# A change to a kernel

A Trainium2 kernel in raw Bass for eight cores. Each change is traced through the code before it is run; then its result is given, and at the end why.

## The inputs

From the reference program:

~~~python
kernel_name = 'mk_prb_d1_jaxref_1024_b3e958'
def setup_inputs(seed: int = 0):
    np.random.seed(seed)
    _w = jnp.asarray
    def _L0_attn_setup():
        import jax, jax.numpy as jnp
        import numpy as np
        EMBED_DIM = 1024
        NUM_HEADS = 16
        HEAD_DIM = EMBED_DIM // NUM_HEADS
        key = jax.random.key(seed)
        k1, k2, k3 = jax.random.split(key, 3)
        B, S, E = (2, 2048, EMBED_DIM)
        x = jax.random.normal(k1, (B, S, E), dtype=jnp.float32)
        w_qkv = jax.random.normal(k2, (3 * E, E), dtype=jnp.float32) * (1.0 / np.sqrt(E))
        w_out = jax.random.normal(k3, (E, E), dtype=jnp.float32) * (1.0 / np.sqrt(E))
        return {'x': x, 'w_qkv': w_qkv, 'w_out': w_out}
    _L0_attn_in = _L0_attn_setup()
    def _L0_ffn_setup():
        import jax, jax.numpy as jnp
        import numpy as np
        B, S, D, H, E, K = (4, 2048, 1024, 4096, 4, 2)
        key = jax.random.key(seed)
        ks = jax.random.split(key, 7)
        s1 = 1.0 / np.sqrt(D)
        s2 = 1.0 / np.sqrt(H)
        return {'x': jax.random.normal(ks[0], (B, S, D), jnp.float32), 'w1': jax.random.uniform(ks[1], (E, D, H), jnp.float32, -s1, s1), 'b1': jax.random.uniform(ks[2], (E, H), jnp.float32, -s1, s1), 'w2': jax.random.uniform(ks[3], (E, H, D), jnp.float32, -s2, s2), 'b2': jax.random.uniform(ks[4], (E, D), jnp.float32, -s2, s2), 'wr': jax.random.uniform(ks[5], (D, E), jnp.float32, -s1, s1), 'br': jax.random.uniform(ks[6], (E,), jnp.float32, -s1, s1)}
    _L0_ffn_in = _L0_ffn_setup()
    _d = {
        "L0_attn_x": _L0_attn_in["x"],
        "L0_attn_w_qkv": _L0_attn_in["w_qkv"],
        "L0_attn_w_out": _L0_attn_in["w_out"],
        "L0_ffn_w1": _L0_ffn_in["w1"],
        "L0_ffn_b1": _L0_ffn_in["b1"],
        "L0_ffn_w2": _L0_ffn_in["w2"],
        "L0_ffn_b2": _L0_ffn_in["b2"],
        "L0_ffn_wr": _L0_ffn_in["wr"],
        "L0_ffn_br": _L0_ffn_in["br"],
    }
    _x0 = _d["L0_attn_x"]
    _d["L0_attn_x"] = jax.random.normal(jax.random.fold_in(jax.random.key(seed), 1), (8, 2048, 1024), dtype=_x0.dtype)
    del _x0
    return _d
~~~

## The kernel

This version passes the check below. Parts that the changes do not touch are left out, as marked.

~~~python
import contextlib
import numpy as np
import concourse.bass as bass
import concourse.mybir as mybir
from concourse.bass_utils import run_bass_kernel_spmd
F32 = mybir.dt.float32
BF16 = mybir.dt.bfloat16
I32 = mybir.dt.int32
AF = mybir.ActivationFunctionType
ALU = mybir.AluOpType
AX = mybir.AxisListType
S = 2048
D = 1024
NE = 4
HID = 4096
NTS = 16
NDC = 8
NPAIR = 8
CAP = 1088
NT = 8
XS = 1152
NQT = 8
STEPS = [(hp, qt, s) for hp in range(NPAIR) for qt in range(NQT) for s in range(qt + 1)]
N_ST = len(STEPS)
PER_PAIR = N_ST // NPAIR
def is_last(i):
    return STEPS[i][2] == STEPS[i][1]
def is_first(i):
    return STEPS[i][2] == 0
def blocks_of(i):
    hp, qt, s = STEPS[i]
    return (2 * s, 256), (2 * s + 1, 128 if s == qt else 256)
def step_cost(i):
    return 0.9 if is_last(i) else 1.0
LAST_N = np.cumsum([is_last(i) for i in range(N_ST)]).tolist()
LOG_PIECES = [(ts, k) for ts in range(NTS) for k in range(NE)]
ROUTE = ("logits", "max", "cmp", "mask", "gate", "gate2", "gate3")
LATE = ("cum", "slot", "slot2", "high", "low", "scr", "B0", "B1", "B2", "B3", "B4",
        "A0a", "A0b", "A1a", "A1b", "A2a", "A2b", "A3a", "A3b")
N_LOG = 3 * len(LOG_PIECES) - 2
STEP_LATE = N_LOG + 11
NP = 6
P_MOVE = (198, 252)
I_GATHER = 234
def tile_groups():
    order = []
    for ts in range(NTS):
        order.append(("v", 0, ts))
        if ts % 4 == 3:
            order += [("k", 0, ts // 4), ("q", 0, ts // 4)]
    n_front = len(order)
    size = {"k": 8, "q": 8, "v": 8, "o": 8, "rank": 1, "list": 16, "x": 4}
    due, free = {}, {}
    for hp in range(1, NPAIR):
        for tt in range(4):
            due[("k", hp, tt)] = PER_PAIR * hp + tt * (2 * tt + 1) + 2 * tt
            due[("q", hp, tt)] = PER_PAIR * hp + tt * (2 * tt + 1)
            free[("k", hp, tt)] = free[("q", hp, tt)] = PER_PAIR * (hp - 1) - 2
    for ts in range(NTS):
        n = ts // 2
        due[("v", 1, ts)] = 4 * PER_PAIR + n * (n + 1) // 2 + n + 4
        free[("v", 1, ts)] = 0
    todo = sorted(due, key=lambda g: (due[g], g[0], g[2]))
    total = 8 * len(todo) + 72
    all_ = sum(step_cost(k) for k in range(N_ST))
    done, at, soon, now = {}, [None, 0], [], [0]
    n_qk, n_a, n_b, n_c = [[0] * (N_ST // 2 + 1) for _ in range(4)]
    def pull(n):
        got, end = 0, False
        while n > 0 and not end:
            if at[0] is None:
                ready = [x for x in todo if free[x] <= now[0]]
                if soon and not (ready and due[ready[0]] <= now[0] + 9):
                    g = soon.pop(0)
                else:
                    if not ready:
                        break
                    g = ready[0]
                    todo.remove(g)
                at[0], at[1] = g, 0
                order.append(g)
            at[1] += 1
            n, got = n - 1, got + 1
            if at[1] == size[at[0][0]]:
                done[at[0]] = now[0]
                at[0] = None
                end = True
        return got, end
    def need(step):
        late = [g for g in todo if due[g] <= step]
        left = size[at[0][0]] - at[1] if at[0] else 0
        return 8 * len(late) + left if late or at[0] and due.get(at[0], 999) <= step else 0
    pops, cum, n_list = 0, 0.0, 0
    for j in range(N_ST // 2 + 1):
        i = 2 * j
        now[0] = i
        while need(i + 3):
            got, _ = pull(1)
            n_qk[j] += got
            pops += got
        cum += sum(step_cost(k) for k in (i, i + 1) if k < N_ST)
        if i == N_LOG + 6:
            soon.append(("rank",))
            pops -= 1
        if i >= STEP_LATE + len(LATE) and n_list < NE:
            soon.append(("list", n_list))
            n_list += 1
            pops -= 16
        for b in range(3):
            if i == I_GATHER + 8 * b + 10:
                soon += [("x", t, half) for t in range(3 * b, 3 * b + 3) for half in range(2)]
                pops -= 24
        for k in (i - 8, i - 7):
            if k >= 7 * PER_PAIR and is_last(k) and STEPS[k][1] % 2 == 1:
                q = STEPS[k][1] // 2
                for ts in range(4 * q, 4 * q + 4):
                    for half in range(2):
                        todo.append(("o", ts, half))
                        due[todo[-1]], free[todo[-1]] = 999, 0
        want = max(0, int(round(total * min(1.0, cum / all_))) - pops, need(i + 7))
        if i >= 2 and is_first(i - 2) and not is_last(i - 2):
            n_a[j], _ = pull(want)
        elif i >= 2 and is_last(i - 2) or soon and soon[0][0] == "x" and at[0] is None:
            n_b[j], _ = pull(want)
        n_c[j], _ = pull(max(want - n_a[j] - n_b[j], 4 if soon and soon[0][0] == "x" else 0))
        pops += n_a[j] + n_b[j] + n_c[j]
    n_loop = len(order)
    todo += [("o", ts, half) for ts in range(NTS) for half in range(2)
             if ("o", ts, half) not in done and ("o", ts, half) not in todo and ("o", ts, half) != at[0]]
    for g in todo:
        free[g] = 0
    while todo or at[0]:
        pull(1)
    return order, size, n_front, n_loop, n_qk, n_a, n_b, n_c, done
ORDER, SIZE, N_FRONT, N_LOOP, N_QK, N_A, N_B, N_C, DONE_AT = tile_groups()
PLACE = {g: n for n, g in enumerate(ORDER)}
def kq_done(hp):
    gs = [(x, hp, tt) for x in "kq" for tt in range(4)]
    return max(DONE_AT.get(g, -2) for g in gs) + 2, max(PLACE[g] for g in gs)
BANK = {g: (0, 1, 5, 6)[n % 4] if n < N_FRONT else 0 if n < N_LOOP else (2, 3, 4, 0)[(n - N_LOOP) % 4]
        for n, g in enumerate(ORDER)}
def on_act(g):
    return g[0] == "v" and g[1] == 0 or g[0] == "o" and g[2] == 1 and PLACE[g] >= N_LOOP
def before_in_bank(n):
    same = [p for p in range(n) if BANK[ORDER[p]] == BANK[ORDER[n]]]
    return same[-1] if same else -1
EV_ACT = np.cumsum([on_act(g) for g in ORDER]).tolist()
EV_DVE = np.cumsum([not on_act(g) for g in ORDER]).tolist()
def finished(start, n):
    out, pos = [], 0
    for g in ORDER[N_FRONT:]:
        pos += SIZE[g[0]]
        if start < pos <= start + n:
            out.append(g)
    return out, start + n
def rows_done(j):
    start = sum(N_QK[:j]) + sum(N_A[:j]) + sum(N_B[:j]) + sum(N_C[:j])
    out, _ = finished(start, N_QK[j] + N_A[j] + N_B[j] + N_C[j])
    return [g[1] for g in out if g[0] == "o" and g[2] == 1]
def build_nc():
    nc = bass.Bass("TRN2", target_bir_lowering=False)
    x_h = nc.dram_tensor("x", [S, D], F32, kind="ExternalInput")
    wqk_h = nc.dram_tensor("wqk", [NPAIR, 128, 2048], F32, kind="ExternalInput")
    wv_h = nc.dram_tensor("wv", [2, 128, 4096], F32, kind="ExternalInput")
    wo_h = nc.dram_tensor("wo", [128, 8192], F32, kind="ExternalInput")
    w1_h = nc.dram_tensor("w1", [NE, D, HID], F32, kind="ExternalInput")
    b1_h = nc.dram_tensor("b1t", [128, 128], F32, kind="ExternalInput")
    w2_h = nc.dram_tensor("w2", [NE, HID, D], F32, kind="ExternalInput")
    b2_h = nc.dram_tensor("b2", [NE, D], F32, kind="ExternalInput")
    wr_h = nc.dram_tensor("wrt", [NE, D], F32, kind="ExternalInput")
    br_h = nc.dram_tensor("br", [NE], F32, kind="ExternalInput")
    y_h = nc.dram_tensor("y", [S, D], F32, kind="ExternalOutput")
    xn_h = nc.dram_tensor("xn_tm", [S, D], BF16, kind="Internal")
    crow_h = nc.dram_tensor("crow", [NE, D], F32, kind="Internal")
    y2 = y_h.ap().rearrange("n (h d) -> (n h) d", h=2)
    base = (nc.sbuf_base + 31) // 32 * 32
    def at(name, shape, dt, off):
        return nc.alloc_sbuf_tensor_at(name, shape, dt, offset=base + off)
    top = [0]
    def small(name, shape, dt=F32):
        size = 2 if dt == BF16 else 4
        for s in shape[1:]:
            size *= s
        t = at(name, shape, dt, top[0])
        top[0] += (size + 31) // 32 * 32
        return t
# ... lines 187 to 227 left out
    high = small("high", [128, 64])
    low = small("low", [128, 64])
# ... lines 230 to 241 left out
    SMALL = 10304
# ... lines 243 to 245 left out
    o_g = o_v + 49152
    o_qk = o_g + 8192
# ... lines 248 to 269 left out
    i128 = at("i128", [128, 128], I32, o_xg + 16384)
    amat = [at(f"amat{e}", [128, 2048], BF16, o_wv + 4096 * e) for e in range(NE)]
    bmat = at("bmat", [128, 5120], BF16, o_xg)
    scr = at("scr", [128, 1024], F32, o_xg + 10240)
    lst = at("lst", [128, 320], F32, o_xg + 14336)
    NXT = 12
    xt = [at(f"xt{t}", [128, 1024], F32, o) for t, o in
          enumerate([o_cat + 4096 * t for t in range(8)] + [o_p + 4096 * t for t in range(4)])]
    xnb = [at(f"xnb{i}", [128, 1024], BF16, (o_g if i < 4 else o_qk) + 2048 * i) for i in range(8)]
    xl = [at(f"xl{i}", [128, 1024], F32, o) for i, o in
          enumerate((o_g, o_g + 4096, o_cat + 24576, o_cat + 28672))]
    xr = [at(f"xr{i}", [128, 1024], F32, o) for i, o in enumerate((o_wp, o_wp + 4096, o_g, o_g + 4096))]
    w1b = [at(f"w1b{i}", [128, 4096], BF16, o_xn + 8192 * i) for i in range(4)]
    h_sb = at("h_sb", [128, 16 * CAP], BF16, o_v)
    b2bc = at("b2bc", [128, 1024], F32, o_v + 34816)
    cbc = at("cbc", [128, 1024], F32, o_v + 34816 + 4096)
    cful = at("cful", [128, 1024], F32, o_v + 34816 + 8192)
    yh = at("yh", [128, 512], F32, o_v + 34816 + 12288)
    cp = at("cp", [128, 512], F32, o_p + 16384)
    w2b = [at(f"w2b{i}", [128, 4096], BF16, o_qk + 8192 * i) for i in range(4)]
    yacc = at("yacc", [128, NT * 1024], F32, o_cat)
    xg = [at("xg0", [128, 8 * XS], BF16, o_xg), at("xg1", [128, 8 * XS], BF16, o_wv)]
    xstA = [at(f"xstA{i}", [128, 1024], BF16, o_g + 2048 * i) for i in range(3)]
    NB = 7
    xstB = [at(f"xstB{i}", [128, 1024], BF16, o_wv + 18432 + 2048 * i if i < 3 else o_g + 2048 * (i - 3))
            for i in range(NB)]
    assert o_xg + 18432 <= nc.sbuf_top - base, (o_xg + 18432, nc.sbuf_top - base)
    SC = [nc.alloc_psum_tensor(f"SC{i}", [128, 1024], F32) for i in range(3)]
    PC = nc.alloc_psum_tensor("PC", [128, 512], F32)
    PF = nc.alloc_psum_tensor("PF", [128, 512], F32)
    ACC = PC
    FB = [PF[:], PC[:], SC[0][:, 0:512], SC[0][:, 512:1024], SC[1][:, 0:512],
          SC[2][:, 0:512], SC[2][:, 512:1024]]
    PH = [SC[2][:, 0:512], SC[2][:, 512:1024], PC[:], PF[:]]
    PY = [SC[0][:], SC[1][:]]
    ctx = contextlib.ExitStack()
    def sem(name):
        return ctx.enter_context(nc.semaphore(name))
    s_con, s_b1, s_br, s_wr = sem("consts"), sem("b1"), sem("br"), sem("wr")
    s_x, s_xl = [sem(f"x{t}") for t in range(NXT)], [sem(f"xl{b}") for b in range(4)]
    s_wva, s_wv, s_wq, s_wo = sem("wv0a"), [sem("wv0"), sem("wv1")], [sem("wq0"), sem("wq1")], sem("wo")
    s_mv, s_r = sem("mean_var"), sem("rstd")
    s_xnb, s_xs, s_tin = sem("xnb_made"), [sem(f"xn_stored{b}") for b in range(8)], sem("xn_transposed")
    s_tea = sem("xn_evicted")
    s_g, s_gev, s_gea = sem("group_done"), sem("group_evicted_dve"), sem("group_evicted_act")
    s_lx = sem("logits_of_tile")
    s_qk, s_exp, s_msk, s_av = sem("scores"), sem("exp"), sem("masked"), sem("values")
    s_nb, s_ln, s_rcp, s_cat = sem("acc_copied"), sem("log_sum"), sem("inv_sum"), sem("cat_made")
    s_dif, s_ex, s_msk2, s_lists = sem("gate_dif"), sem("gate_exp"), sem("mask2_made"), sem("list_operands")
    s_idx, s_hp, s_hps, s_hidx = sem("idx_made"), sem("half_made"), sem("half_shifted"), sem("half_idx_made")
    s_xy, s_y0 = sem("x_in_y"), [sem(f"y0_{b}") for b in range(4)]
    s_ga, s_xz = [sem(f"gathA{t}") for t in range(3)], sem("xg_zeroed")
    s_gb, s_tr, s_xe = [sem(f"gathB{t}") for t in range(NB)], sem("rows_transposed"), sem("rows_evicted")
    s_w1, s_w2 = [sem(f"w1_{b}") for b in range(4)], [sem(f"w2_{b}") for b in range(4)]
    s_b2, s_cp, s_crow, s_cbc = sem("b2_row"), sem("cp_made"), sem("crow_stored"), sem("cbc_read")
    s_cful, s_yhf, s_yf = sem("cful_made"), sem("yh_final"), sem("y_final")
    s_h, s_gelu, s_py, s_pye = sem("h_done"), sem("gelu"), sem("py_done"), sem("py_evicted")
    s_sc, s_sch, s_scc = sem("scat"), sem("scat_half"), sem("scat_const")
    mv3 = mv[:].rearrange("p (t c) -> p t c", c=2)
    def v_pair(half, ts):
        return bass.AP(v_sb, ts * 1536 + half * 768, [[NTS * 1536, 128], [192, 4], [128, 2], [1, 64]])
    def p_of(i):
        if i % NP < 4:
            return p_fix[i % NP]
        return p_mov[sum(i >= m for m in P_MOVE)][i % NP - 4]
    class Stage:
        def __init__(self, slot0, chunks, half):
            self.slot0, self.chunks, self.half = slot0, chunks, half
            self.n = len(chunks)
            self.at = [sum(chunks[:k]) for k in range(self.n)]
            self.py = {}
            for step in range(8):
                for t in (["h"] if half else []) + list(range(NT)):
                    self.py[(step, t)] = len(self.py)
        def tile_q(self, e_, t):
            return e_ * 16 + self.slot0 // 128 + t
    main = Stage(0, (364, 364, 360), True)
    rest = Stage(1024, (512, 512), False)
    MAIN_PY = len(main.py)
# ... lines 349 to 351 left out
    def rows_before(first, e_):
        return 9 * (e_ - 1) if first else 27 + 8 * e_
    def turned(f, e_, u, hc):
        t = {1: 0, 2: 1, 3: 2, 4: 3, 5: 4, 6: 5, 7: 6, 12: 7, 13: 8}.get(hc, 9) if u else 9
        return t if e_ < NE - 1 and t < (9 if f else 8) else None
    def sp_b2(s, e_):
        s.dma_start(b2bc[:], bass.AP(b2_h, e_ * D, [[0, 128], [1, D]])).then_inc(s_b2, 16)
    def sp_crow(s, e_):
        s.wait_ge(s_cp, e_ + 1)
        for k in range(2):
            s.dma_start(bass.AP(crow_h, e_ * D + k * 512, [[512, 1], [1, 512]]),
                        cp[64 * k + 63:64 * k + 64, :]).then_inc(s_crow, 16)
        s.wait_ge(s_crow, 32 * (e_ + 1))
        s.dma_start(cbc[:], bass.AP(crow_h, e_ * D, [[0, 128], [1, D]])).then_inc(s_cbc, 16)
    def sp_ffn(s, st):
        f = st.half
        for e_ in range(NE):
            if f:
                sp_crow(s, e_)
                if e_ < NE - 1:
                    s.wait_ge(s_cful, e_ + 1)
                    sp_b2(s, e_ + 1)
            else:
                if e_ > 0:
                    s.wait_ge(s_pye, PY0[f] + st.py[(2 * e_ - 1, NT - 1)] + 1)
                s.dma_start(cbc[:], bass.AP(crow_h, e_ * D, [[0, 128], [1, D]])).then_inc(s_cbc, 16)
    def sp_prog(s):
        for ts in range(NTS):
# ... lines 380 to 389 left out
        for b in range(8):
            s.wait_ge(s_xs[b], 32)
        for ts in range(NTS):
            if ts >= 4:
                s.wait_ge(s_lx, ts - 3)
            s.dma_start(xl[ts % 4][:], x_h.ap()[ts * 128:(ts + 1) * 128, :]).then_inc(s_xl[ts % 4], 16)
        for ts in range(NTS):
            s.wait_ge(s_av, N_LOG + 2 * ts)
            s.dma_start(y_h.ap()[ts * 128:(ts + 1) * 128, :], x_h.ap()[ts * 128:(ts + 1) * 128, :]).then_inc(s_xy, 16)
        s.wait_ge(s_hp, 1)
# ... lines 400 to 407 left out
    def pool_wqk(g, hp):
        g.dma_start(wp[hp % 2][:], wqk_h.ap()[hp]).then_inc(s_wq[hp % 2], 16)
    def pool_wv(g, i):
        g.dma_start(wv[i][:], wv_h.ap()[i]).then_inc(s_wv[i], 16)
    def pool_w1(g, step, b):
        e_, u = divmod(step, 2)
        g.dma_start(w1b[b][:].rearrange("p (dc hh) -> p dc hh", hh=512),
                    w1_h.ap()[e_, :, u * 2048 + b * 512:u * 2048 + (b + 1) * 512]
                    .rearrange("(dc p) hh -> p dc hh", p=128)).then_inc(s_w1[b], 16)
    def pool_w2(g, step, b):
        e_, u = divmod(step, 2)
        r0 = u * 2048 + b * 512
        g.dma_start(w2b[b][:].rearrange("p (hc d2) -> p hc d2", d2=1024),
                    w2_h.ap()[e_, r0:r0 + 512, :].rearrange("(hc p) d2 -> p hc d2", p=128)).then_inc(s_w2[b], 16)
    def pool_gather(g, q, buf, sem_):
        g.indirect_dma_start(buf[:], None, xn_h.ap(), bass.IndirectOffsetOnAxis(idx_sb[:, q:q + 1], 0)
                             ).then_inc(sem_, 16)
    def pool_expert_rows(g, st, e_, ts):
        for t in ts:
            m = rows_before(st.half, e_) + t
            if m >= NB:
                g.wait_ge(s_tr, m - NB + 1)
            pool_gather(g, st.tile_q(e_, t), xstB[m % NB], s_gb[m % NB])
    def pool_scatter(g, q, src, sem_):
        g.indirect_dma_start(y_h.ap(), bass.IndirectOffsetOnAxis(idx_sb[:, q:q + 1], 0), src, None,
                             compute_op=ALU.add).then_inc(sem_, 16)
    def pool_const(g, e_, t):
        q = e_ * 16 + 8 + t
        if t == 0:
            g.indirect_dma_start(y_h.ap(), bass.IndirectOffsetOnAxis(uidx[:, q:q + 1], 0), cful[0:64, :],
                                 None, compute_op=ALU.add).then_inc(s_scc, 16)
        else:
            pool_scatter(g, q, cful[:], s_scc)
# ... lines 441 to 486 left out
    def pool_cat(g, m):
        hp, q = divmod(m, 4)
        g.wait_ge(s_rcp, m + 1)
        o = hp * S + q * 512
        g.tensor_tensor(cat[0:64, o:o + 512], nb[m % 2][0:64, 0:512], rcp[0:64, :], ALU.mult)
        g.tensor_tensor(cat[64:128, o:o + 512], nb[m % 2][64:128, 512:1024], rcp[64:128, :], ALU.mult).then_inc(s_cat)
        g.wait_ge(s_cat, m + 1)
    def pool_add_y(g, ts):
        for half in range(2):
            gr = ("o", ts, half)
            g.wait_ge(s_gea if on_act(gr) else s_gev, (EV_ACT if on_act(gr) else EV_DVE)[PLACE[gr]])
        g.dma_start(y_h.ap()[ts * 128:(ts + 1) * 128, :], xr[ts % 4][:], accum_op=ALU.add
                    ).then_inc(s_y0[ts % 4], 16)
    def pool_prog(g):
# ... lines 501 to 537 left out
                        pattern=[[1, 4], [-1, 4]], channel_multiplier=0)
        g.affine_select(out=tri_bf[:], in_=tri_bf[:], compare_op=ALU.is_ge, fill=0.0,
                        base=0, pattern=[[1, 128]], channel_multiplier=-1).then_inc(s_con)
        for ts in range(NTS):
            if ts == 12:
                pool_wqk(g, 1)
                pool_wv(g, 1)
            g.wait_ge(s_xnb, ts + 1)
            g.dma_start(xn_h.ap()[ts * 128:(ts + 1) * 128, :], xnb[ts % 8][:]).then_inc(s_xs[ts % 8], 16)
        rows = 0
        for i in range(N_ST):
            for k in (i - 7, i - 8):
                if 0 <= k and is_last(k) and STEPS[k][1] % 2 == 1 and k + (8 if STEPS[k][1] == 1 else 7) == i:
                    pool_cat(g, LAST_N[k] // 2 - 1)
            for hp in range(NPAIR - 2):
                if i == kq_done(hp)[0]:
                    g.wait_ge(s_g, kq_done(hp)[1] + 1)
                    pool_wqk(g, hp + 2)
            if i == I_GATHER:
                g.wait_ge(s_idx, 1)
                g.dma_start(wo[:], wo_h.ap()).then_inc(s_wo, 16)
            if i >= I_GATHER and (i - I_GATHER) % 8 == 0 and rows < 9:
                if rows:
                    g.wait_ge(s_g, PLACE[("x", rows - 1, 1)] + 1)
                for t in range(rows, rows + 3):
                    pool_gather(g, t, xstA[t % 3], s_ga[t % 3])
                rows += 3
                for k in range(3):
                    g.wait_ge(s_ga[k], 16 * (rows // 3))
            if i == kq_done(7)[0]:
                g.wait_ge(s_g, kq_done(7)[1] + 1)
                for b in range(4):
                    pool_w1(g, 0, b)
                g.wait_ge(s_xy, 16 * NTS)
            if i % 2 == 0 and i > kq_done(7)[0]:
                for ts in rows_done(i // 2 - 1):
                    pool_add_y(g, ts)
        for j in (N_ST // 2 - 1, N_ST // 2):
            for ts in rows_done(j):
                pool_add_y(g, ts)
        pool_cat(g, 31)
        added = [ts for j in range(N_ST // 2 + 1) for ts in rows_done(j)]
        for ts in range(len(added), NTS):
            if ts == max(12, len(added)):
                g.wait_ge(s_cat, 32)
                for b in range(4):
                    pool_w2(g, 0, b)
            pool_add_y(g, ts)
        g.wait_ge(s_hidx, 1)
        pool_ffn(g, main)
        with g.If(g.value_load(nmxi[0:1, 0:1]) > CAP - 1):
            pool_ffn(g, rest)
    cursor = [0, 0]
    def pe_group_mm(t, n):
        while n > 0:
            place, dc = cursor
            gr = ORDER[place]
            kind, b = gr[0], BANK[gr]
            if dc == 0:
                prev = before_in_bank(place)
                if prev >= 0:
                    t.wait_ge(s_gea if on_act(ORDER[prev]) else s_gev,
                              (EV_ACT if on_act(ORDER[prev]) else EV_DVE)[prev])
                if kind in "kq":
                    hp, tt = gr[1:]
                    t.wait_ge(s_wq[hp % 2], 16 * (hp // 2 + 1))
                    t.wait_ge(s_tea, 4 * tt + 4)
                if kind == "v":
                    half, ts = gr[1:]
                    t.wait_ge(s_wv[half] if half else s_wva, 16)
                    t.wait_ge(s_tea, ts + 1)
                if kind == "o":
                    t.wait_ge(s_wo, 16)
                    t.wait_ge(s_cat, 28 + gr[1] // 4 + 1)
                if kind == "x":
                    t.wait_ge(s_ga[gr[1] % 3], 16 * (gr[1] // 3 + 1))
                if kind == "rank":
                    t.wait_ge(s_msk2, 1)
                if kind == "list":
                    t.wait_ge(s_lists, gr[1] + 1)
            if kind == "rank":
                t.matmul(FB[0][:, 0:64], tri[:], mask2[:], start=True, stop=True)
                t.matmul(FB[0][:, 64:128], onesq[:], mask2[:], start=True, stop=True).then_inc(s_g)
            elif kind == "x":
                ch = gr[2] * 4 + dc
                m = t.matmul(FB[b][:, dc * 128:(dc + 1) * 128], xstA[gr[1] % 3][:, ch * 128:(ch + 1) * 128],
                             identb[:], start=True, stop=True)
                if dc == 3:
                    m.then_inc(s_g)
            elif kind == "list":
                e_, ts = gr[1], dc
                m = t.matmul(FB[b][:, 0:80], amat[e_][:, ts * 128:(ts + 1) * 128],
                             bmat[:, (ts * 4 + e_) * 80:(ts * 4 + e_ + 1) * 80], start=(ts == 0), stop=(ts == NTS - 1))
                if ts == NTS - 1:
                    m.then_inc(s_g)
            else:
                if kind == "v":
                    half, ts = gr[1:]
                    if (half, ts, dc) == (0, 0, 4):
                        t.wait_ge(s_wv[0], 16)
                    lhs = xn_fm[:, dc * S + ts * 128:dc * S + (ts + 1) * 128]
                    rhs = wv[half][:, dc * 512:(dc + 1) * 512]
                elif kind == "o":
                    ts, half = gr[1:]
                    lhs = cat[:, dc * S + ts * 128:dc * S + (ts + 1) * 128]
                    rhs = wo[:, dc * 1024 + half * 512:dc * 1024 + (half + 1) * 512]
                else:
                    hp, tt = gr[1:]
# ... lines 646 to 649 left out
                if dc == NDC - 1:
                    m.then_inc(s_g)
            cursor[1] += 1
            if cursor[1] == SIZE[kind]:
                cursor[0], cursor[1] = place + 1, 0
            n -= 1
    def pe_xn(t, ts):
        tb = SC[ts % 2]
        t.wait_ge(s_xnb, ts + 1)
        if ts >= 2:
            t.wait_ge(s_tea, ts - 1)
        for dc in range(NDC):
            m = t.matmul(tb[:, dc * 128:(dc + 1) * 128], xnb[ts % 8][:, dc * 128:(dc + 1) * 128],
                         identb[:], start=True, stop=True)
        m.then_inc(s_tin)
    def pe_scores(t, i):
# ... lines 666 to 670 left out
        else:
            for b in (5, 6):
                prev = max(p for p in range(N_FRONT) if BANK[ORDER[p]] == b)
                t.wait_ge(s_gea if on_act(ORDER[prev]) else s_gev,
                          (EV_ACT if on_act(ORDER[prev]) else EV_DVE)[prev])
        if is_first(i) or s % 2 == 0:
            t.wait_ge(s_gev, max(EV_DVE[PLACE[("k", hp, (2 * s + 1) // 4)]], EV_DVE[PLACE[("q", hp, qt // 2)]]))
        for u, (kb, n) in enumerate(blocks_of(i)):
            for h in range(2):
                m = t.matmul(SC[i % 3][:, h * 512 + u * 256:h * 512 + u * 256 + n],
                             k_sb[hp % 2][h * 64:h * 64 + 64, kb * 128:(kb + 1) * 128],
                             q_sb[hp % 2][h * 64:h * 64 + 64, (qt + 1) * 256 - n:(qt + 1) * 256],
                             start=True, stop=True)
        m.then_inc(s_qk)
    def pe_values(t, i):
        hp, qt, s = STEPS[i]
# ... lines 687 to 691 left out
        if on_act(g):
            t.wait_ge(s_gea, EV_ACT[PLACE[g]])
        else:
            t.wait_ge(s_gev, EV_DVE[PLACE[g]])
        if i == 0:
            prev = max(p for p in range(N_FRONT) if BANK[ORDER[p]] == 1)
            t.wait_ge(s_gea if on_act(ORDER[prev]) else s_gev,
                      (EV_ACT if on_act(ORDER[prev]) else EV_DVE)[prev])
        elif is_first(i):
# ... lines 701 to 719 left out
        for dc in range(NDC):
# ... lines 721 to 723 left out
    def pe_ffn(t, st):
# ... lines 725 to 728 left out
        for step in range(8):
            e_, u = divmod(step, 2)
            if u == 0 and f:
                t.wait_ge(s_xz, e_ + 1)
            elif u == 0:
                t.wait_ge(s_xe, rows_before(f, e_) + 8)
            for hc in range(16):
# ... lines 736 to 741 left out
                for k in range(n):
# ... lines 743 to 747 left out
                    elif i == 3:
                        last = max(p for p in range(len(ORDER)) if BANK[ORDER[p]] == 0)
                        t.wait_ge(s_gea if on_act(ORDER[last]) else s_gev,
                                  (EV_ACT if on_act(ORDER[last]) else EV_DVE)[last])
                    elif i == 2:
# ... lines 753 to 791 left out
        for ts in range(NTS):
# ... lines 793 to 820 left out
    def act_v_out(a, ts):
        gr = ("v", 0, ts)
        a.wait_ge(s_g, PLACE[gr] + 1)
        a.activation(v_pair(0, ts), FB[BANK[gr]].rearrange("p (a h c) -> p a h c", h=2, c=64),
                     AF.Identity).then_inc(s_gea)
    def act_o_out(a, gr):
        ts = gr[1]
        a.wait_ge(s_g, PLACE[gr] + 1)
        if ts >= 4:
            a.wait_ge(s_y0[ts % 4], 16 * (ts // 4))
        a.activation(xr[ts % 4][:, 512:1024], FB[BANK[gr]], AF.Identity).then_inc(s_gea)
    def act_xn_out(a, ts):
        a.wait_ge(s_tin, ts + 1)
        a.activation(bass.AP(xn_fm, ts * 128, [[NDC * S, 128], [S, NDC], [1, 128]]),
                     SC[ts % 2][:, 0:1024].rearrange("p (c t) -> p c t", t=128), AF.Identity).then_inc(s_tea)
    def act_rstd(a, ts):
        a.wait_ge(s_mv, ts + 1)
        a.activation(std_a[:, ts:ts + 1], mv3[:, ts:ts + 1, 1], AF.Ln, bias=ceps[:, 0:1])
        a.drain()
        a.activation(r_a[:, ts:ts + 1], std_a[:, ts:ts + 1], AF.Exp, scale=-0.5).then_inc(s_r)
    def act_exp(a, i):
        a.wait_ge(s_qk, i + 1)
        if i >= NP:
            a.wait_ge(s_av, i - NP + 1)
        if i == P_MOVE[0] + 4:
            a.wait_ge(s_lx, NTS)
        n = 384 if is_last(i) else 512
        a.activation(p_of(i)[:].rearrange("p (h c) -> p h c", h=2)[:, :, 0:n],
                     SC[i % 3][:].rearrange("p (h c) -> p h c", h=2)[:, :, 0:n],
                     AF.Exp, bias=cneg8[:, 0:1], scale=0.125).then_inc(s_exp)
    def act_log(a, m, h):
        b = nb[m % 2]
        if h == 0:
            a.wait_ge(s_nb, 2 * m + 2)
            if m >= 1:
                a.wait_ge(s_cat, m)
            a.activation(rcp[0:64, :], b[64:128, 0:512], AF.Ln)
        else:
            a.activation(rcp[64:128, :], b[0:64, 512:1024], AF.Ln).then_inc(s_ln)
    def act_inverse(a, m):
        a.wait_ge(s_ln, m + 1)
        a.activation(rcp[:], rcp[:], AF.Exp, scale=-1.0).then_inc(s_rcp)
    def act_sums(a, i):
        for d in range(4, 8):
            k = i - d
            if 0 <= k < N_ST and is_last(k) and STEPS[k][1] % 2 == 1:
                m = LAST_N[k] // 2 - 1
                at_ = {1: (5, 6, 7), 7: (4, 4, 5)}.get(STEPS[k][1], (4, 5, 6))
                if d == at_[0]:
                    act_log(a, m, 0)
                if d == at_[1]:
                    act_log(a, m, 1)
                if d == at_[2]:
                    act_inverse(a, m)
# ... lines 875 to 887 left out
    def act_prog(a):
# ... lines 889 to 891 left out
                act_rstd(a, m)
            if 1 <= m < NTS + 1:
                act_xn_out(a, m - 1)
            if m >= 3:
                act_v_out(a, m - 3)
        act_exp(a, 0)
        for i in range(N_ST):
            if i + 1 < N_ST:
                act_exp(a, i + 1)
            if i == N_LOG + 2:
                a.wait_ge(s_dif, 1)
                a.activation(exa[:], g2a[:], AF.Exp).then_inc(s_ex)
            act_sums(a, i)
        for i in range(N_ST, N_ST + 7):
            act_sums(a, i)
        for gr in ORDER[N_LOOP:]:
            if on_act(gr):
                act_o_out(a, gr)
        a.wait_ge(s_b1, 16)
# ... lines 911 to 918 left out
    cmpb4 = cmpb[:].rearrange("p (t e j) -> p t e j", e=4, j=4)
    def dve_logit(v, ts, k):
        v.drain()
        if k == 0:
            v.wait_ge(s_xl[ts % 4], 16 * (ts // 4 + 1))
        m = v.scalar_tensor_tensor(junk[:], xl[ts % 4][:], mv[:, 2 * ts:2 * ts + 1], wr_bc[:, k * 1024:(k + 1) * 1024],
                                   ALU.subtract, ALU.mult, accum_out=lraw[:, ts * 4 + k:ts * 4 + k + 1])
        if k == NE - 1:
            m.then_inc(s_lx)
    def dve_route(v, what):
# ... lines 929 to 977 left out
        if what == "slot":
            v.tensor_copy(nef[:], cumA[:, 60:64])
            v.tensor_tensor(cumB[:], cumA[:], totf[:], ALU.subtract)
            v.drain()
            v.tensor_reduce(nmxf[:], nef[:], AX.X, ALU.max)
            v.tensor_tensor(spf[:], spf[:], cumB[:], ALU.add)
            v.drain()
            v.tensor_copy(nmxi[:], nmxf[:])
        if what == "slot2":
            v.tensor_tensor(unf[:].rearrange("p (ts k) -> p ts k", k=4), bass.AP(tid_f, 0, [[16, 128], [1, 16], [0, 4]]),
                            bass.AP(nef, 0, [[4, 128], [0, 16], [1, 4]]), ALU.add)
# ... lines 989 to 991 left out
            v.tensor_tensor(spf[:], spf[:], unf[:], ALU.subtract)
            v.drain()
            v.tensor_tensor(spf[:], spf[:], mask2[:], ALU.mult)
            v.drain()
            v.tensor_tensor(posf[:], spf[:], unf[:], ALU.add)
        scr3 = scr[:].rearrange("p (q k) -> p q k", k=16)
        if what == "high":
            v.tensor_tensor(scr3, bass.AP(posf, 0, [[64, 128], [1, 64], [0, 16]]),
                            bass.AP(thr16, 0, [[16, 128], [0, 64], [1, 16]]), ALU.is_ge)
            v.drain()
            v.tensor_reduce(high[:], scr3, AX.X, ALU.add)
        if what == "low":
            v.scalar_tensor_tensor(low[:], high[:], -128.0, posf[:], ALU.mult, ALU.add)
        if what == "scr":
            v.tensor_tensor(scr3, bass.AP(high, 0, [[64, 128], [1, 64], [0, 16]]),
                            bass.AP(iota16, 0, [[16, 128], [0, 64], [1, 16]]), ALU.is_equal)
        b3 = bmat[:].rearrange("p (q c k) -> p q c k", c=5, k=16)
        if what == "B0":
            v.tensor_scalar_mul(b3[:, :, 0, :], scr3, tid_f[:, 0:1])
        if what == "B1":
            v.tensor_tensor(bass.AP(bmat, 16, [[5120, 128], [320, 16], [80, 4], [1, 16]]),
                            scr[:].rearrange("p (t e k) -> p t e k", e=4, k=16),
                            bass.AP(iota16, 0, [[16, 128], [1, 16], [0, 4], [0, 16]]), ALU.mult)
        if what in ("B2", "B3", "B4"):
            c = int(what[1]) - 2
            g = (g1, g2, g3)[c]
            v.tensor_tensor(b3[:, :, 2 + c, :], scr3, bass.AP(g, 0, [[64, 128], [1, 64], [0, 16]]), ALU.mult)
        if what[0] == "A":
            e_, t0 = int(what[1]), 8 * (what[2] == "b")
            if what == "A0a":
                v.wait_ge(s_av, P_MOVE[0])
            m = v.tensor_tensor(amat[e_][:, t0 * 128:(t0 + 8) * 128].rearrange("p (t j) -> p t j", j=128),
                                bass.AP(low, e_ + 4 * t0, [[64, 128], [4, 8], [0, 128]]),
# ... lines 1025 to 1041 left out
    def dve_half_lists(v):
        g3d = gate_sb[:].rearrange("p (e k) -> p e k", e=NE)
        v.tensor_scalar(not63[:], last63[:], -1.0, 1.0, ALU.mult, ALU.add)
        v.wait_ge(s_hps, 32)
        v.drain()
        v.tensor_scalar(hidx[:], hpf[:, 0:4], 2.0, upper[:, 0:1], ALU.mult, ALU.add).then_inc(s_hidx)
        v.tensor_scalar(hgate[:], hpf[:, 4:8], last63[:, 0:1], not63[:, 0:1], ALU.mult, ALU.add)
        v.tensor_scalar(g3d[:, :, 8], g3d[:, :, 8], from63[:, 0:1], None, ALU.mult)
        v.drain()
        v.tensor_scalar(homg[:], hgate[:], -1.0, 1.0, ALU.mult, ALU.add)
    def dve_group_out(v, gr):
        if on_act(gr):
            return
        v.wait_ge(s_g, PLACE[gr] + 1)
        bank = FB[BANK[gr]]
        if gr[0] in "kq":
            hp, tt = gr[1:]
            dst = (q_sb if gr[0] == "q" else k_sb)[hp % 2]
            v.tensor_copy(dst[:, tt * 512:(tt + 1) * 512], bank).then_inc(s_gev)
        elif gr[0] == "v":
            half, ts = gr[1:]
            v.tensor_copy(v_pair(half, ts), bank.rearrange("p (a h c) -> p a h c", h=2, c=64)).then_inc(s_gev)
        elif gr[0] == "o":
            ts, half = gr[1:]
            if ts >= 4:
                v.wait_ge(s_y0[ts % 4], 16 * (ts // 4))
            v.tensor_copy(xr[ts % 4][:, half * 512:(half + 1) * 512], bank).then_inc(s_gev)
# ... lines 1069 to 1071 left out
        elif gr[0] == "rank":
            v.tensor_copy(spf[:], FB[0][:, 0:64])
            v.tensor_copy(totf[:], FB[0][:, 64:128]).then_inc(s_gev)
        else:
            v.tensor_copy(lst[:, gr[1] * 80:(gr[1] + 1) * 80], bank[:, 0:80]).then_inc(s_gev)
            if PLACE[gr] == max(PLACE[("list", e_)] for e_ in range(NE)):
                dve_lists(v)
    def dve_mask(v, i):
        v.wait_ge(s_exp, i + 1)
        d = p_of(i)[:].rearrange("p (b c) -> p b c", b=4)[:, :, 0:128]
        v.tensor_tensor(d, d, bass.AP(tri_bf, 0, [[128, 128], [0, 4], [1, 128]]), ALU.mult).then_inc(s_msk)
    def dve_acc(v, i):
        n = LAST_N[i] - 1
        m, half = divmod(n, 2)
        if m >= 2:
            v.wait_ge(s_cat, m - 1)
        v.wait_ge(s_av, i + 1)
        v.tensor_copy(bass.AP(nb[m % 2], half * 256, [[1024, 128], [512, 2], [1, 256]]),
                      ACC[:].rearrange("p (h c) -> p h c", h=2)).then_inc(s_nb)
# ... lines 1091 to 1113 left out
    def dve_const(v, e_):
        v.wait_ge(s_cbc, 16 * (e_ + 1))
        v.wait_ge(s_scc, 16 * 8 * e_)
        v.tensor_tensor(cful[:], cbc[:], b2bc[:], ALU.add).then_inc(s_cful)
        for k in range(2):
            m = v.scalar_tensor_tensor(yh[64 * k:64 * k + 64, :], cbc[64 * k:64 * k + 64, 512 * k:512 * k + 512],
                                       homg[64 * k:64 * k + 64, e_:e_ + 1], yh[64 * k:64 * k + 64, :],
                                       ALU.mult, ALU.add)
        m.then_inc(s_yhf)
# ... lines 1123 to 1164 left out
    def dve_zero(v, e_):
        v.drain()
        v.memset(bass.AP(xg[e_ % 2], CAP - 1, [[8 * XS, 128], [XS, 8], [1, 1]]), 0.0).then_inc(s_xz)
    def dve_turned(v, f, e_, tile):
        m = rows_before(f, e_) + tile
        v.wait_ge(s_tr, m + 1)
        v.tensor_copy(bass.AP(xg[e_ % 2], tile * 128, [[8 * XS, 128], [XS, 8], [1, 128]]),
                      PY[m % 2].rearrange("p (c t) -> p c t", t=128)).then_inc(s_xe)
    def dve_item(v, i):
        if i % 3 == 0 and i // 3 < len(LOG_PIECES):
            dve_logit(v, *LOG_PIECES[i // 3])
        if N_LOG <= i < N_LOG + len(ROUTE):
            dve_route(v, ROUTE[i - N_LOG])
        if STEP_LATE <= i < STEP_LATE + len(LATE):
            dve_route(v, LATE[i - STEP_LATE])
    def dve_prog(v):
        front = ORDER[:N_FRONT]
        for m in range(NTS + 1):
            if m < NTS:
                v.wait_ge(s_x[m % NXT], 16 * (m // NXT + 1))
                for h in range(2):
                    v.bn_stats(bst[:, (m % 4) * 12 + h * 6:(m % 4) * 12 + h * 6 + 6],
                               xt[m % NXT][:, h * 512:(h + 1) * 512])
                v.drain()
                v.bn_aggr(mv[:, 2 * m:2 * m + 2],
                          bst[:, (m % 4) * 12:(m % 4) * 12 + 12].rearrange("p (h c) -> p h c", c=6)).then_inc(s_mv)
            if m >= 1:
                ts = m - 1
                v.wait_ge(s_r, ts + 1)
                if ts >= 8:
                    v.wait_ge(s_tin, ts - 7)
                    v.wait_ge(s_xs[ts % 8], 16)
                v.tensor_scalar(xnb[ts % 8][:], xt[ts % NXT][:], mv[:, 2 * ts:2 * ts + 1], r_a[:, ts:ts + 1],
                                ALU.subtract, ALU.mult).then_inc(s_xnb)
# ... lines 1199 to 1213 left out
        for j in range(N_ST // 2 + 1):
            i = 2 * j
            out, pos = finished(pos, N_QK[j] + N_A[j])
            for gr in out:
                dve_group_out(v, gr)
            if j and is_last(i - 2):
                dve_acc(v, i - 2)
            if i < N_ST and is_last(i):
                dve_mask(v, i)
            out, pos = finished(pos, N_B[j])
            for gr in out:
                dve_group_out(v, gr)
            if j and is_last(i - 1):
                dve_acc(v, i - 1)
            out, pos = finished(pos, N_C[j])
            for gr in out:
                dve_group_out(v, gr)
            if i < N_ST and is_last(i + 1):
                dve_mask(v, i + 1)
            if i < N_ST:
                dve_item(v, i)
                dve_item(v, i + 1)
            if i == I_GATHER + 16:
                dve_half_lists(v)
        dve_zero(v, 0)
        out, pos = finished(pos, 10 ** 6)
        for gr in out:
            dve_group_out(v, gr)
        dve_ffn(v, main)
        v.drain()
        with v.If(v.value_load(nmxi[0:1, 0:1]) > CAP - 1):
            v.tensor_scalar(omg[:], gate_sb[:], -1.0, None, ALU.mult)
            v.drain()
            dve_ffn(v, rest)
    with nc.Block() as blk:
# ... lines 1249 to 1252 left out
        blk.scalar(act_prog)
    return nc, ctx
_CACHE = {}
def kernel(L0_attn_x, L0_attn_w_qkv, L0_attn_w_out, L0_ffn_w1, L0_ffn_b1,
# ... lines 1257 to 1282 left out
~~~

## The check

Each version is built for the chip and then run in the instruction-level simulator with its race detector on. The run must end, and the outputs must be finite and agree with the reference within bounds. A version can fail by a data race, a semaphore race, a deadlock, NaN or inf, wrong values, a read of memory that it has not written, or a refusal by the build. The simulator fills memory that was never written with NaN and refuses most reads of bytes that still belong to an earlier tile.

## Change 1, to the kernel above

~~~diff
--- before.py
+++ after.py
@@ -35,13 +35,18 @@
 LAST_N = np.cumsum([is_last(i) for i in range(N_ST)]).tolist()
 LOG_PIECES = [(ts, k) for ts in range(NTS) for k in range(NE)]
 ROUTE = ("logits", "max", "cmp", "mask", "gate", "gate2", "gate3")
-LATE = ("cum", "slot", "slot2", "high", "low", "scr", "B0", "B1", "B2", "B3", "B4",
+LATE = ("cum", "slot", "slot2", "high", "high2", "scr", "B0", "B1", "B2", "B3", "B4",
         "A0a", "A0b", "A1a", "A1b", "A2a", "A2b", "A3a", "A3b")
-N_LOG = 3 * len(LOG_PIECES) - 2
-STEP_LATE = N_LOG + 11
+LOG0 = 6
+def log_piece(i):
+    n, at = divmod(i - LOG0, 5)
+    return 2 * n + at // 2 if i >= LOG0 and at in (0, 2) and 2 * n + at // 2 < len(LOG_PIECES) else None
+N_LOG = LOG0 + 5 * len(LOG_PIECES) // 2 - 2
+STEP_LATE = N_LOG + 2 * len(ROUTE)
 NP = 6
-P_MOVE = (198, 252)
-I_GATHER = 234
+P_MOVE = (174, 252)
+I_GATHER = (230, 254)
+X_TILES = (range(0, 4), range(4, 9))
 def tile_groups():
     order = []
     for ts in range(NTS):
@@ -61,7 +66,7 @@
         due[("v", 1, ts)] = 4 * PER_PAIR + n * (n + 1) // 2 + n + 4
         free[("v", 1, ts)] = 0
     todo = sorted(due, key=lambda g: (due[g], g[0], g[2]))
-    total = 8 * len(todo) + 72
+    total = 8 * len(todo) + 64
     all_ = sum(step_cost(k) for k in range(N_ST))
     done, at, soon, now = {}, [None, 0], [], [0]
     n_qk, n_a, n_b, n_c = [[0] * (N_ST // 2 + 1) for _ in range(4)]
@@ -99,19 +104,19 @@
             n_qk[j] += got
             pops += got
         cum += sum(step_cost(k) for k in (i, i + 1) if k < N_ST)
-        if i == N_LOG + 6:
+        if i == N_LOG + 10:
             soon.append(("rank",))
             pops -= 1
-        if i >= STEP_LATE + len(LATE) and n_list < NE:
+        if i >= STEP_LATE + 2 * len(LATE) and n_list < NE:
             soon.append(("list", n_list))
             n_list += 1
             pops -= 16
-        for b in range(3):
-            if i == I_GATHER + 8 * b + 10:
-                soon += [("x", t, half) for t in range(3 * b, 3 * b + 3) for half in range(2)]
-                pops -= 24
+        for b in range(2):
+            if i == I_GATHER[b] + 10:
+                soon += [("x", t, half) for t in X_TILES[b] for half in range(2)]
+                pops -= 8 * len(X_TILES[b])
         for k in (i - 8, i - 7):
-            if k >= 7 * PER_PAIR and is_last(k) and STEPS[k][1] % 2 == 1:
+            if k >= 7 * PER_PAIR and is_last(k) and STEPS[k][1] == 1:
                 q = STEPS[k][1] // 2
                 for ts in range(4 * q, 4 * q + 4):
                     for half in range(2):
@@ -289,7 +294,8 @@
     w2b = [at(f"w2b{i}", [128, 4096], BF16, o_qk + 8192 * i) for i in range(4)]
     yacc = at("yacc", [128, NT * 1024], F32, o_cat)
     xg = [at("xg0", [128, 8 * XS], BF16, o_xg), at("xg1", [128, 8 * XS], BF16, o_wv)]
-    xstA = [at(f"xstA{i}", [128, 1024], BF16, o_g + 2048 * i) for i in range(3)]
+    xstA = [at(f"xstA{i}", [128, 1024], BF16, o) for i, o in
+            enumerate([o_g, o_g + 2048, o_g + 4096, o_g + 6144, o_qk + 4096, o_qk + 6144])]
     NB = 7
     xstB = [at(f"xstB{i}", [128, 1024], BF16, o_wv + 18432 + 2048 * i if i < 3 else o_g + 2048 * (i - 3))
             for i in range(NB)]
@@ -318,7 +324,7 @@
     s_dif, s_ex, s_msk2, s_lists = sem("gate_dif"), sem("gate_exp"), sem("mask2_made"), sem("list_operands")
     s_idx, s_hp, s_hps, s_hidx = sem("idx_made"), sem("half_made"), sem("half_shifted"), sem("half_idx_made")
     s_xy, s_y0 = sem("x_in_y"), [sem(f"y0_{b}") for b in range(4)]
-    s_ga, s_xz = [sem(f"gathA{t}") for t in range(3)], sem("xg_zeroed")
+    s_ga, s_xz = [sem(f"gathA{t}") for t in range(9)], sem("xg_zeroed")
     s_gb, s_tr, s_xe = [sem(f"gathB{t}") for t in range(NB)], sem("rows_transposed"), sem("rows_evicted")
     s_w1, s_w2 = [sem(f"w1_{b}") for b in range(4)], [sem(f"w2_{b}") for b in range(4)]
     s_b2, s_cp, s_crow, s_cbc = sem("b2_row"), sem("cp_made"), sem("crow_stored"), sem("cbc_read")
@@ -332,6 +338,8 @@
         if i % NP < 4:
             return p_fix[i % NP]
         return p_mov[sum(i >= m for m in P_MOVE)][i % NP - 4]
+    def x_place(t):
+        return t if t < 6 else t - 6
     class Stage:
         def __init__(self, slot0, chunks, half):
             self.slot0, self.chunks, self.half = slot0, chunks, half
@@ -544,7 +552,6 @@
                 pool_wv(g, 1)
             g.wait_ge(s_xnb, ts + 1)
             g.dma_start(xn_h.ap()[ts * 128:(ts + 1) * 128, :], xnb[ts % 8][:]).then_inc(s_xs[ts % 8], 16)
-        rows = 0
         for i in range(N_ST):
             for k in (i - 7, i - 8):
                 if 0 <= k and is_last(k) and STEPS[k][1] % 2 == 1 and k + (8 if STEPS[k][1] == 1 else 7) == i:
@@ -553,20 +560,21 @@
                 if i == kq_done(hp)[0]:
                     g.wait_ge(s_g, kq_done(hp)[1] + 1)
                     pool_wqk(g, hp + 2)
-            if i == I_GATHER:
+            if i == I_GATHER[0]:
                 g.wait_ge(s_idx, 1)
+            if i == I_GATHER[1]:
+                g.wait_ge(s_qk, 7 * PER_PAIR)
+                g.wait_ge(s_g, PLACE[("x", 3, 1)] + 1)
+            if i in I_GATHER:
+                for t in X_TILES[I_GATHER.index(i)]:
+                    pool_gather(g, t, xstA[x_place(t)], s_ga[t])
+                for t in X_TILES[I_GATHER.index(i)]:
+                    g.wait_ge(s_ga[t], 16)
+            if i == I_GATHER[0]:
                 g.dma_start(wo[:], wo_h.ap()).then_inc(s_wo, 16)
-            if i >= I_GATHER and (i - I_GATHER) % 8 == 0 and rows < 9:
-                if rows:
-                    g.wait_ge(s_g, PLACE[("x", rows - 1, 1)] + 1)
-                for t in range(rows, rows + 3):
-                    pool_gather(g, t, xstA[t % 3], s_ga[t % 3])
-                rows += 3
-                for k in range(3):
-                    g.wait_ge(s_ga[k], 16 * (rows // 3))
             if i == kq_done(7)[0]:
                 g.wait_ge(s_g, kq_done(7)[1] + 1)
-                for b in range(4):
+                for b in range(2):
                     pool_w1(g, 0, b)
                 g.wait_ge(s_xy, 16 * NTS)
             if i % 2 == 0 and i > kq_done(7)[0]:
@@ -578,6 +586,8 @@
         pool_cat(g, 31)
         added = [ts for j in range(N_ST // 2 + 1) for ts in rows_done(j)]
         for ts in range(len(added), NTS):
+            if ts in (8, 10):
+                pool_w1(g, 0, ts // 2 - 2)
             if ts == max(12, len(added)):
                 g.wait_ge(s_cat, 32)
                 for b in range(4):
@@ -610,7 +620,7 @@
                     t.wait_ge(s_wo, 16)
                     t.wait_ge(s_cat, 28 + gr[1] // 4 + 1)
                 if kind == "x":
-                    t.wait_ge(s_ga[gr[1] % 3], 16 * (gr[1] // 3 + 1))
+                    t.wait_ge(s_ga[gr[1]], 16)
                 if kind == "rank":
                     t.wait_ge(s_msk2, 1)
                 if kind == "list":
@@ -620,7 +630,7 @@
                 t.matmul(FB[0][:, 64:128], onesq[:], mask2[:], start=True, stop=True).then_inc(s_g)
             elif kind == "x":
                 ch = gr[2] * 4 + dc
-                m = t.matmul(FB[b][:, dc * 128:(dc + 1) * 128], xstA[gr[1] % 3][:, ch * 128:(ch + 1) * 128],
+                m = t.matmul(FB[b][:, dc * 128:(dc + 1) * 128], xstA[x_place(gr[1])][:, ch * 128:(ch + 1) * 128],
                              identb[:], start=True, stop=True)
                 if dc == 3:
                     m.then_inc(s_g)
@@ -898,7 +908,7 @@
         for i in range(N_ST):
             if i + 1 < N_ST:
                 act_exp(a, i + 1)
-            if i == N_LOG + 2:
+            if i == N_LOG + 6:
                 a.wait_ge(s_dif, 1)
                 a.activation(exa[:], g2a[:], AF.Exp).then_inc(s_ex)
             act_sums(a, i)
@@ -998,9 +1008,9 @@
         if what == "high":
             v.tensor_tensor(scr3, bass.AP(posf, 0, [[64, 128], [1, 64], [0, 16]]),
                             bass.AP(thr16, 0, [[16, 128], [0, 64], [1, 16]]), ALU.is_ge)
-            v.drain()
+        if what == "high2":
             v.tensor_reduce(high[:], scr3, AX.X, ALU.add)
-        if what == "low":
+            v.drain()
             v.scalar_tensor_tensor(low[:], high[:], -128.0, posf[:], ALU.mult, ALU.add)
         if what == "scr":
             v.tensor_tensor(scr3, bass.AP(high, 0, [[64, 128], [1, 64], [0, 16]]),
@@ -1171,12 +1181,11 @@
         v.tensor_copy(bass.AP(xg[e_ % 2], tile * 128, [[8 * XS, 128], [XS, 8], [1, 128]]),
                       PY[m % 2].rearrange("p (c t) -> p c t", t=128)).then_inc(s_xe)
     def dve_item(v, i):
-        if i % 3 == 0 and i // 3 < len(LOG_PIECES):
-            dve_logit(v, *LOG_PIECES[i // 3])
-        if N_LOG <= i < N_LOG + len(ROUTE):
-            dve_route(v, ROUTE[i - N_LOG])
-        if STEP_LATE <= i < STEP_LATE + len(LATE):
-            dve_route(v, LATE[i - STEP_LATE])
+        if log_piece(i) is not None:
+            dve_logit(v, *LOG_PIECES[log_piece(i)])
+        n = (i - N_LOG) // 2
+        if i >= N_LOG and i % 2 == 0 and n < len(ROUTE) + len(LATE):
+            dve_route(v, (ROUTE + LATE)[n])
     def dve_prog(v):
         front = ORDER[:N_FRONT]
         for m in range(NTS + 1):
@@ -1233,7 +1242,7 @@
             if i < N_ST:
                 dve_item(v, i)
                 dve_item(v, i + 1)
-            if i == I_GATHER + 16:
+            if i == I_GATHER[1]:
                 dve_half_lists(v)
         dve_zero(v, 0)
         out, pos = finished(pos, 10 ** 6)
~~~

### Trace

1. Hunks in order.
- Constants: "low" becomes "high2"; `log_piece`; `N_LOG`, `STEP_LATE`, `P_MOVE`, `I_GATHER` (now a pair) and `X_TILES`.
- `tile_groups`: `total`, the enqueue steps of rank, list and x, and only q=0 "o" groups enter in the loop.
- `xstA`: six buffers, adding o_g+6144, o_qk+4096 and o_qk+6144. `s_ga`: nine semaphores. `x_place` is new.
- Pool: two gather batches, the `wo` load placed after the first, and `pool_w1` split 2+2.
- PE: x waits and operands. ACT: `exa` exp moved to N_LOG+6.
- DVE: high/high2 split, the ROUTE and LATE items of `dve_item` every second step, `dve_half_lists` at I_GATHER[1].

2. Numbers. PER_PAIR = 36 and N_ST = 288. `N_LOG = 6 + 160 - 2 = 164` and `STEP_LATE = 178`. Piece 0 is at i=6; piece 63 (n=31, at=2) is at 6+155+2 = 163. All 64 pieces fall before 164. ROUTE runs at 164, 166, ..., 176. "cum" is at 178, "slot" at 180, "high" at 184, A0a at 200 and A3b at 214.

3. Does exp 178 block? `i == P_MOVE[0] + 4` gives 178, and 178 % 6 = 4, so it is the first use of the second movable pair. It waits for s_lx = 16, which comes from the DVE item at 163. That is well behind, so it closes.

4. The high/high2 split: the reduce follows `scr3` by a full item, and a drain stands between `high` and `low`. The opening of `dve_route` is left out. The old "scr" and "B0" pair already crossed items with no printed drain, so whatever stands at the opening cannot be read here. Not decisive.

5. ACT's `exa` wait sits after exp(171). The line that increments `s_dif` is left out. If it is in "mask" (i=170, j=85), DVE needs `dve_mask(171)`, that is s_exp = 172, which ACT has already issued. No cycle shows there.

6. Gathers. Batch 0 uses places 0..3. Batch 1 uses tiles 4..8 at places 4, 5, 0, 1, 2, after `s_g` for ("x",3,1) and `s_qk` = 252. Each tile has its own semaphore at 16, and PE waits for it. Whether o_qk+4096 belongs to an even-pair buffer is left out; the s_qk wait fits that. Later, `pool_w2` over o_qk follows s_cat = 32. That count comes after the last values matmul, and the Trainium skill's TensorE page says matmuls complete in program order. The x reads are therefore over.

7. `pool_w1` split: at most four rows are added in the loop, since only ts 0..3 enter `todo` there. Thus ts = 8 and 10 are reached, giving b = 2 and 3. Closes.

8. Rank against "cum" and "slot". Producer, in `dve_group_out`: `v.tensor_copy(spf[:], FB[0][:, 0:64])` and `v.tensor_copy(totf[:], ...)`. Consumers, in "slot": `v.tensor_tensor(cumB[:], cumA[:], totf[:], ALU.subtract)` and `v.tensor_tensor(spf[:], spf[:], cumB[:], ALU.add)`. These are on the same queue, so only the position of rank in ORDER puts the producer first. Question: is rank pulled between its enqueue at i=174 and "slot" at i=180?

9. The rule in `pull`: `if soon and not (ready and due[ready[0]] <= now[0] + 9)`. At 174, rank is passed over while a ready group has due <= 183. Dues near there:
- Pairs 1-4: 32 groups, last due 144+27 = 171.
- v(1,ts): 148 + n(n+1)/2 + n with n = ts//2. ts 12, 13 give 175; ts 14, 15 give 183.
- Pair 5 (free from 142): q0 and k0 180, q1 183, k1 185, q2 190, k2 194, q3 201, k3 207.

Up to due 181 there are 32+14+2 = 48 groups, or 384 pieces. Up to 183 there are 51 groups, or 408 pieces. Up to 185 there are 52, or 416.

10. The pace. `total` = 576+64 = 640 and `all_` = 8·35.2 = 281.6. Through step 171 cum is 140.8+27.3 = 168.1, target 382. Through 173 it is 170.1, target 387. Through 175 it is 172.1, target 391. `need` forces nothing beyond this earlier: 46 groups (368) are due by 175 when i=168, and the target there is already about 377. The early work done while later pairs are not free is v groups of low ts, all within the first 48.

11. By hand.
- i=172: only `n_c`. It finishes group 48 at 384 and stops, because `end` is set.
- i=174: rank enters `soon` and pops drops by one. Step 172 is first, so `n_a` pulls with want 8. `ready[0]` is q(5,1), due 183 <= 183, so it is taken and its eight pieces use the want.
- i=176: need(183) = 16. `n_c` pulls v(1,14), due 183 <= 185, and ends.
- i=178: need(185) = 16. v(1,15), due 183 <= 187, is taken.
- i=180: k(5,1), due 185 <= 189, is taken.
- i=184: q(5,2), due 190 <= 193. i=188: k(5,2), due 194 <= 197. q(5,3) follows from 194.

Rank stays in `soon` through all of this. Getting it out by 176 would need 408 pieces done at 174 or 416 at 176, against a pace of about 391 and 396. The margin is more than a rounding.

12. The old constants, as a check: rank entered at 196 with target 193.5/281.6·648 = 445, so 55 groups were complete, q(5,3) among them. The next due was 207 > 205, so rank went in before the old "cum" at 201. The new earlier enqueue falls where pair 5 and the last v groups are still urgent.

13. Effect on DVE. At j=89 (i=178) "cum" runs, and at j=90 "slot" runs. `dve_group_out` for rank is traced many steps later, near i=200, since `finished` follows ORDER. "slot" therefore reads `totf` and `spf` before `dve_group_out` writes them. "cum" is left out, but the printed reads in "slot" suffice. No semaphore blocks DVE there, so it does not hang first; it reads bytes never written under those names. NaN slots would follow.

14. The remaining point, `dve_half_lists` at 254: it waits for s_hps, which comes through SP after s_av = 194. Nothing there comes earlier than step 13.

15. Weighing: the fault in steps 8-13 is fixed by the build-time order and holds on every schedule. It comes before the gather changes of step 6. The forecast is a read of unwritten `totf` and `spf` in the routing stage, with NaN as the consequence if the read itself were not refused.

Verdict before the run: it reads memory that it has not written, or goes out of bounds (chance of passing: 5 in 100).

### Result

The version failed with a data race.

~~~text
RaceCondition: Single-core race (core 0)
WRITE(k1_103) without proper synchronization with prior op READ(xnb6_153) that updates xn_stored6 to 32, but this WRITE only waited on xn_stored6 >= 16. The prior op is SDMA packets on SWDGE queue 0 (qPoolDynamic) engines 0,1,2,3,4,5,6,7,8,9,10,11,12,13,14,15 (#19 on engine 0).
Prior Instruction I-396 :  PL DMACopy out=[dt.bfloat16@xn_tm_set+1835008:[[1024, 128], [1, 1024]]] in=[dt.bfloat16@xnb6_153_set:[[1024, 128], [1, 1024]]] queue=qPoolDynamic mode=Copy oob_is_err=True cce_op=AluOpType.bypass single_packet=False ant_dge_precooked=False  update:S[xn_stored6]+=16
Current Instruction I-17901 : DVE TensorCopy out=[dt.bfloat16@k1_103_set:[[2048, 128], [1, 512]]] in=[dt.float32@PF_set:[[512, 128], [1, 512]]]  update:S[group_evicted_dve]++1
~~~

## Trying a fix

The read is Pool's second store of `xnb[6]` (ts 14), which raises `s_xs[6]` to 32. The write is `dve_group_out` copying PF into `k_sb[1]`, whose bytes overlap `xnb[6]`. DVE's only printed direct wait there is 16, for reusing `xnb`. Before the change, `dve_item` at i=0 waited for `s_xl[0]`, which SP raises only after all eight `s_xs` reach 32. `LOG0 = 6` moves that to i=6, while group ("k",1,0), eight pieces at about four per pair of steps, leaves earlier. The repair supplies the eight waits before the loop; this keeps `LOG0` and covers q as well. Trace steps 8 to 11 also hold: rank, enqueued at 174, is passed over beyond "slot" at 180. It is one piece, so it gets priority in `pull`.

~~~diff
--- before.py
+++ after.py
@@ -76,5 +76,5 @@
             if at[0] is None:
                 ready = [x for x in todo if free[x] <= now[0]]
-                if soon and not (ready and due[ready[0]] <= now[0] + 9):
+                if soon and (soon[0][0] == "rank" or not (ready and due[ready[0]] <= now[0] + 9)):
                     g = soon.pop(0)
                 else:
@@ -1221,4 +1221,6 @@
         v.wait_ge(s_br, 16)
         pos = 0
+        for b in range(8):
+            v.wait_ge(s_xs[b], 32)
         for j in range(N_ST // 2 + 1):
             i = 2 * j
~~~

The stores need only `s_xnb`, already raised, so the eight waits end and order every later write to `k_sb[1]` and `q_sb[1]`. Rank goes first at i=174 and is evicted before "cum" at 178. v(1,15) then moves to the forced pulls at i=180, just in time for its due step 183. Recounted, the fourth list finishes at 224, before Pool's wait at 230. The risks are the left-out lines that raise `s_msk2`, and other overlaps behind the first race. Chance of passing: 66 in 100.

The patched version passed the check.

The run confirms that the patched version passes, though it was not run on a chip. The eight waits cure the race and keep `LOG0`. The waits for `s_xs[0]` to `s_xs[3]` guard `xnb[0]` to `xnb[3]`, which lie at `o_g`, so the reported overlap does not need them. The rank hunk rests on the recount; no run tested it alone, and the left-out `s_msk2` line stays unread.

## Why change 1 failed

The deciding rule is in the message: a buffer's second store is covered by its second count, 32, not by 16. The Trainium skill's DMA page agrees that only the full count shows that a DMA is done. The passing kernel had that order through SP and the first `dve_logit`, not through a wait of the copy itself. The pair-1 weights gave no cover, since Pool issues them before tile 14's store.

On a chip nothing orders the write after the store's read, so corrupted rows in `xn_tm` are possible.

The trace in hindsight. Step 2 wrote "Piece 0 is at i=6" and treated it as schedule arithmetic. It did not list the wait that moved with it: `v.wait_ge(s_xl[ts % 4], 16 * (ts // 4 + 1))`. Step 3 checked only the last logit. No step asked which DVE writes now come before the first one. The printed `xnb` offsets (`o_qk + 2048 * i`, so from `o_qk + 8192`, for buffers 4 to 7), SP's waits for 32, DVE's wait for 16 and k(1,0)'s `free` of -2 showed the hole. The k1 address is not printed, but `o_qk` being the k/q area was already assumed in step 6.

The second fault, steps 8 to 13, recounts correctly: 48 groups end at 384, and q(5,1), due 183, passes rank at 174. It is likely real in the failing version but was not shown by a run, as the race stopped that version first. The patched version gives rank priority, so its pass neither proves nor refutes the fault. Step 15 is right that this fault comes before the gather changes, but its forecast and the verdict named the wrong first failure, since the race comes at j=1.

To carry over. When a change delays the first instruction of a schedule, list the waits it carries and what they cover transitively. Then check every write on that engine that now runs ahead of those waits, especially into a buffer whose last DMA read was not waited for, because the only wait names a count that an earlier DMA already reaches.
